# A change to a kernel

A Trainium2 kernel in raw Bass. Each change is traced through the code before it is run; then its result is given, and at the end why.

## The inputs

From the reference program:

~~~python
kernel_name = 'mk_gnn_resnorm_d1_gnn_r8_d41a4d'
_drawn_inputs = setup_inputs
def setup_inputs(seed: int=0):
    np.random.seed(seed)
    _w = jnp.asarray
    def _rec_inputs():
        import jax
        import jax.numpy as jnp
        _gk = jax.random.key(seed)
        x = -0.0001978 + 0.9998 * jax.random.normal(jax.random.fold_in(_gk, 1), (12500, 64), jnp.float32)
        _s = jax.random.randint(jax.random.fold_in(_gk, 2), (100000,), 0, 12500, jnp.int32)
        _d = jax.random.randint(jax.random.fold_in(_gk, 3), (100000,), 0, 12500, jnp.int32)
        _loop = jnp.arange(12500, dtype=jnp.int32)
        src = jnp.concatenate([_s, _d, _loop])
        dst = jnp.concatenate([_d, _s, _loop])
        _o = jnp.argsort(dst, stable=True)
        src = src[_o]
        dst = dst[_o]
        edge_attr_64 = 5.93493e-05 + 1.00006 * jax.random.normal(jax.random.fold_in(_gk, 11), (212500, 64), jnp.float32)
        return (x, src, dst, edge_attr_64)
    x, src, dst, edge_attr_64 = _rec_inputs()
    def _L0_gnn_setup():
        import jax, jax.numpy as jnp
        import numpy as np
        N = 12500
        E = 150000
        D = 64
        def leaky_relu(x, slope=0.2):
            return jnp.where(x >= 0, x, slope * x)
        key = jax.random.key(seed)
        ks = jax.random.split(key, 10)
        indices = jax.random.randint(ks[0], (2, E), 0, N, dtype=jnp.int64)
        features = jax.random.normal(ks[1], (N, D), dtype=jnp.float32)
        e_r = jax.random.normal(ks[2], (E, D), dtype=jnp.float32)
        s = 1.0 / np.sqrt(D)
        W1_w = jax.random.normal(ks[3], (D, D), dtype=jnp.float32) * s
        W1_b = jax.random.normal(ks[4], (D,), dtype=jnp.float32) * s
        W2_w = jax.random.normal(ks[5], (D, D), dtype=jnp.float32) * s
        W2_b = jax.random.normal(ks[6], (D,), dtype=jnp.float32) * s
        Watt_w = jax.random.normal(ks[7], (D, D), dtype=jnp.float32) * s
        Watt_b = jax.random.normal(ks[8], (D,), dtype=jnp.float32) * s
        return {'indices': indices, 'features': features, 'e_r': e_r, 'num_nodes': N, 'W1_w': W1_w, 'W1_b': W1_b, 'W2_w': W2_w, 'W2_b': W2_b, 'Watt_w': Watt_w, 'Watt_b': Watt_b}
    _L0_gnn_all = _L0_gnn_setup()
    _L0_gnn_in = {k: v for k, v in _L0_gnn_all.items() if k in ('W1_w', 'W1_b', 'W2_w', 'W2_b', 'Watt_w', 'Watt_b')}
    del _L0_gnn_all
    return {'x': x, 'src': src, 'dst': dst, 'edge_attr_64': edge_attr_64, 'L0_gnn_W1_w': _L0_gnn_in['W1_w'], 'L0_gnn_W1_b': _L0_gnn_in['W1_b'], 'L0_gnn_W2_w': _L0_gnn_in['W2_w'], 'L0_gnn_W2_b': _L0_gnn_in['W2_b'], 'L0_gnn_Watt_w': _L0_gnn_in['Watt_w'], 'L0_gnn_Watt_b': _L0_gnn_in['Watt_b']}
def setup_inputs(seed=0):
    import zlib
    import numpy as np
    out = dict(_drawn_inputs(seed))
    spreads = {}
    factors = {'L0_gnn_Watt_b': 4.767}
    for name, (base, spread) in spreads.items():
        noise = np.random.default_rng([zlib.crc32(name.encode()), seed]).standard_normal(out[name].shape)
        drawn = base * np.exp(spread * noise) if base else spread * noise
        out[name] = jnp.asarray(drawn.astype(out[name].dtype))
    for name, factor in factors.items():
        out[name] = (out[name] * factor).astype(out[name].dtype)
    return out
~~~

## The kernel

This version passes the check below. Parts that the changes do not touch are left out, as marked.

~~~python
from collections import namedtuple
from contextlib import ExitStack
import concourse.bass as bass
from concourse import mybir
ALU = mybir.AluOpType
ACT = mybir.ActivationFunctionType
AX = mybir.AxisListType
F32 = mybir.dt.float32
BF16 = mybir.dt.bfloat16
I32 = mybir.dt.int32
P = 128
TILES = 15
CHUNK = 4
BUFS = 4
SEARCH_ROW = 1700
STEP = 8
PIECES = 4
MASKED = float(2 ** 100)
FAR = MASKED
LOWEST = -3.0e38
SLOPE = 0.2
EPS_ALPHA = 1e-9
EPS_NORM = 1e-5
Block = namedtuple("Block", "n four two fours twos known")
def at_block(turn, k):
    return Block(turn * BUFS + k, k % BUFS, k % 2, turn + k // BUFS, turn * 2 + k // 2, isinstance(turn, int))
def gnn_layer(nc, x, src, dst, edge_attr, w1, b1, w2, b2, watt, batt, out):
    N, D = x.shape
    E, = src.shape
    BLOCKS = (N + P - 1) // P
    LAST = BLOCKS - 1
    LAST_NODES = N - LAST * P
    W = TILES * P
    WINDOWS = (E + W - 1) // W
    FINAL = WINDOWS - 1
    ROWS = E // SEARCH_ROW
    CHUNKS = [range(a, min(a + CHUNK, TILES)) for a in range(0, TILES, CHUNK)]
    NC = len(CHUNKS)
    PIECE_CHUNKS = [range(a, min(a + 2, NC)) for a in range(0, NC, 2)]
    NP = len(PIECE_CHUNKS)
    ROW = 2 * P
    STEPS = [range(a, min(a + STEP, BLOCKS)) for a in range(0, BLOCKS, STEP)]
    EARLY_STEPS = [(w, c) for w in range(2) for c in range(NC)]
    HEAD_STEPS = len(STEPS) + len(EARLY_STEPS)
    CHECK_STEP, FALLS_STEP, BRANCH_STEP = 5, 9, 10
    PIECE = STEP * (len(STEPS) // PIECES)
    TURNS = (FINAL - 2) // BUFS
    EARLY = LAST - 4
    DEVIATED = [(0, EARLY), (EARLY, LAST), (LAST, BLOCKS)]
    POOLED = [(0, EARLY // 2), (EARLY // 2, EARLY)]
    NORMED = [(EARLY, LAST), (LAST, BLOCKS)]
    SCALE = D ** -0.5
    LANES = ROWS
    STATE = D + 2
    assert BLOCKS * P + P >= N + LANES and (BLOCKS - (PIECES - 1) * PIECE) * STATE <= TILES * (2 * D + 1)
    assert D == 64 and ROWS * SEARCH_ROW == E and BLOCKS % 2 == 0 and TURNS * BUFS + 1 < FINAL
    assert (BLOCKS - (PIECES - 1) * PIECE) * D <= TILES * (2 * D + 1) and BUFS == PIECES
    assert BLOCKS <= P and ROWS <= P and W <= E and LAST_NODES > 0 and NP == 2
    with ExitStack() as ctx:
        def sb(name, shape, dt=F32):
            return ctx.enter_context(nc.sbuf_tensor(name, shape, dt))
        def bank(name, dt=F32):
            return ctx.enter_context(nc.psum_tensor(name, [P, 512 * 4 // mybir.dt.size(dt)], dt))
        def sem(name):
            return ctx.enter_context(nc.semaphore(name))
        def by_chunk(name):
            return [sem(f"{name}_{c}") for c in range(NC)]
        def by_piece(name):
            return [sem(f"{name}_{p}") for p in range(NP)]
        table = nc.dram_tensor("table", (N, 2 * D), F32, kind="Internal").ap()
        state = nc.dram_tensor("state", (BLOCKS * P + P, STATE), F32, kind="Internal").ap()
# ... lines 72 to 113 left out
        xw = [sb(f"xw{k}", [P, D]) for k in range(BUFS)]
# ... lines 115 to 144 left out
        z1 = sb("z1", [P, D])
# ... lines 146 to 158 left out
        def by_partition(t):
            return t[0:LAST * P, :].rearrange("(p b) d -> p b d", p=P)
        falling = hotT[0][:, :, :].rearrange("p g n -> p (g n)")[:, 0:SEARCH_ROW - 1]
        taken = [0]
        def part(width, dt=F32):
            taken[0] += width
            view = spare[0:LANES, taken[0] - width:taken[0]]
            return view if dt is F32 else view.bitcast(dt)
# ... lines 167 to 178 left out
        ps_acc = bank("ps_acc")
# ... lines 180 to 221 left out
        gathered = [[sem(f"gathered{k}_{c}") for c in range(NC)] for k in range(BUFS)]
        row_in = [sem(f"row_in{k}") for k in range(2)]
        h_in = [sem(f"h_in{k}") for k in range(2)]
        xw_in = [sem(f"xw_in{k}") for k in range(BUFS)]
# ... lines 226 to 248 left out
        summed = by_piece("summed")
        h_neigh_done = sem("h_neigh_done")
        sp_done = sem("sp_done")
        spT_ps = sem("spT_ps")
        spT_sb = sem("spT_sb")
        out_ps = sem("out_ps")
        y_done = sem("y_done")
        own = {name: sem(f"dve_{name}") for name in
               ("rel", "base", "score", "fwd", "bwd", "row", "gap", "first", "last",
                "sum", "den", "rden", "z1", "z2", "y", "bn", "aggr", "rstd", "own")}
        g_lower_set, g_fresh = scored[0], scored[1]
        g_in = edge_in[0], row_in[0], row_in[1]
        g_got = gathered[2][0:3]
        g_put = gathered[3][0]
        g_back = edge_in[1]
        g_added, g_tanh_done = added[0], tanh_done[0]
        g_wide, g_wide_ps = runs_done, rows_ps
        g_args, g_exps = arg_done, weights_done[0]
        g_sent_done, g_sums_ps, g_new_done = row_done, back_ps, hot_ps[0]
        g_own = own["rel"]
        std_ready = sem("std_ready")
        rstd_ready = sem("rstd_ready")
        centred = sem("centred")
        normed = sem("normed")
        pool_centred = sem("pool_centred")
        pool_normed = sem("pool_normed")
        stored = sem("stored")
        block = ctx.enter_context(nc.Block())
        def head_shape(s):
            if s < len(STEPS):
                return P, len(STEPS[s]) * D
            return D, len(CHUNKS[EARLY_STEPS[s - len(STEPS)][1]]) * P
        def pipeline(e, step):
            def turn(t, k):
                step(*(at_block(t, k + j) for j in (-3, -2, -1, 0, 1, 2)))
            for k in range(-1, BUFS):
                turn(0, k)
            with e.Fori(1, TURNS) as t:
                for k in range(BUFS):
                    turn(t, k)
            for k in range(TURNS * BUFS, WINDOWS + 3):
                turn(0, k)
        def exists(b):
            return not b.known or 0 <= b.n < WINDOWS
        def carried(b):
            return not b.known or 0 < b.n < FINAL
        def edge_at(b):
            return E - W if b.known and b.n == FINAL else b.n * W
        def follows(b, n):
            return not b.known or b.n >= n
        def cols(c):
            return CHUNKS[c][0], CHUNKS[c][-1] + 1
        def piece(p):
            return CHUNKS[PIECE_CHUNKS[p][0]][0], CHUNKS[PIECE_CHUNKS[p][-1]][-1] + 1
        def expanded(g):
            k = g % (2 * CHUNK)
            return ps_hd[g // (2 * CHUNK)][:, k * D:(k + 1) * D]
        def node_rows(t, b, a, z):
            return t[:, bass.ds(b.n, 1), a:z].rearrange("p a d -> p (a d)")
        def normalise(e, a, z, centred, normed, count):
            y = hx[:, a:z, 0:D]
            e.tensor_tensor(y, y, stats[:, a:z, 0:1].to_broadcast([P, z - a, D]), ALU.subtract).then_inc(centred, 1)
            e.wait_ge(centred, count)
            e.tensor_tensor(y, y, rstd[:, a:z].rearrange("p (b a) -> p b a", a=1).to_broadcast([P, z - a, D]),
                            ALU.mult).then_inc(normed, 1)
        def is_general(e):
            e.wait_ge(windows_ready, 1)
            return e.value_load(general_i[0:1, 0:1], min_val=0, max_val=2 * E) > 0
        def piece_blocks(e, body):
            for k in range(PIECES):
                a, z = k * PIECE, (k + 1) * PIECE if k < PIECES - 1 else BLOCKS
                with e.Fori(0, z - a) as i:
                    body(Block(i + a, 0, 0, 0, 0, False), k, i)
        @block.sync
        def _(sp):
            def load_x(k):
                a, z = k * PIECE, (k + 1) * PIECE if k < PIECES - 1 else LAST
                sp.dma_start(x_piece[k][:, 0:z - a, :], by_partition(x)[:, a:z, :]).then_inc(x_in[k], 16)
# ... lines 327 to 339 left out
            for tile, vector in ((b1_bc, b1), (b2_bc, b2)):
                sp.dma_start(tile[:, :], vector.rearrange("(a d) -> a d", a=1).to_broadcast([P, D]))\
                    .then_inc(bias_in, 16)
            def load_indices(b):
                o = edge_at(b)
                for tile, vector in ((src_i[b.four], src), (dst_i[b.four], dst)):
                    sp.dma_start(tile[:, :], vector[bass.ds(o, W)].rearrange("(p g) -> p g", g=TILES))\
                        .then_inc(index_in[b.four], 16)
            sp.wait_ge(old_set, 1)
            sp.dma_start(out[N - P:N, :], y_old[:, :]).then_inc(stored, 16)
# ... lines 350 to 356 left out
            def base_at(b):
                return sp.value_load(base_i[0:1, b.n:b.n + 1] if b.known else base_i[0:1, bass.ds(b.n, 1)],
                                     min_val=0, max_val=N - P)
            def load_edges(b):
                sp.dma_start(edge[b.two][:, :, :],
                             edge_attr[bass.ds(edge_at(b), W), :].rearrange("(p g) d -> p g d", g=TILES))\
                    .then_inc(edge_in[b.two], 16)
# ... lines 364 to 379 left out
            def load_h(b, n):
                sp.dma_start(hw[b.two][:, :], table[bass.ds(n, P), 0:D]).then_inc(h_in[b.two], 16)
            def load_nodes(b, n):
                sp.dma_start(xw[b.four][:, :], x[bass.ds(n, P), :]).then_inc(xw_in[b.four], 16)
            def store_nodes(b, n):
                sp.wait_ge(stored, 16 * (b.n + 1))
                sp.wait_ge(y_done, b.n + 1)
                sp.dma_start(out[bass.ds(n, P), :], y_out[b.two][:, :]).then_inc(stored, 16)
                if b.known and b.n == FINAL - 1:
                    sp.wait_ge(stored, 16 * (FINAL + 1))
                    sp.dma_start(y_old[:, :], out[N - P:N, :]).then_inc(old_in, 16)
            def step(third, before, prev, b, nxt, ahead):
                stores_at = base_at(third) if exists(third) else None
                nodes_at = base_at(b) if exists(b) else None
                h_at = base_at(ahead) if exists(ahead) and follows(ahead, 2) else None
                if exists(nxt):
                    if follows(nxt, 2):
                        sp.wait_ge(consts, 5)
                        sp.wait_ge(scored[NC - 1], nxt.n - 1)
                    load_edges(nxt)
                if exists(b):
                    if follows(b, 2):
                        sp.wait_ge(consts, 5)
                        sp.wait_ge(ids_set, b.n - 1)
                    load_row(b)
                    if follows(b, BUFS):
                        sp.wait_ge(consts, 5)
                        sp.wait_ge(y_done, b.n - (BUFS - 1))
                    load_nodes(b, nodes_at)
                if exists(ahead) and follows(ahead, 2):
                    sp.wait_ge(consts, 5)
                    sp.wait_ge(h_left_set, ahead.n - 1)
                    load_indices(ahead)
                    load_h(ahead, h_at)
                if exists(third):
                    store_nodes(third, stores_at)
            def general_tile(t):
                sp.wait_ge(g_put, (t + 1) * 16)
                sp.dma_start(g_edge, edge_attr.rearrange("(p c) d -> p c d", p=LANES)[:, bass.ds(t, 1), :]
                             .rearrange("p c d -> p (c d)")).then_inc(g_in[0], 16)
                for k, tile, vector in ((1, g_src, src), (2, g_dst, dst)):
                    sp.dma_start(tile, vector.rearrange("(p c) -> p c", p=LANES)[:, bass.ds(t, 1)],
                                 allow_slow_non_contiguous=True).then_inc(g_in[k], 16)
            with sp.If(is_general(sp)):
                with sp.Fori(0, E // LANES) as t:
                    general_tile(t)
                sp.wait_ge(g_put, (E // LANES + 1) * 16)
                for k in range(PIECES):
                    a, z = k * PIECE, (k + 1) * PIECE if k < PIECES - 1 else LAST
# ... lines 429 to 431 left out
                def store(a, z):
                    sp.dma_start(by_partition(out)[:, a:z, :], hx[:, a:z, 0:D])\
                        .then_inc(stored, 16)
# ... lines 435 to 443 left out
            with sp.Else():
                sp.wait_ge(table_out, 16 * (len(STEPS) + 1))
                for n in range(2):
                    load_h(at_block(0, n), base_at(at_block(0, n)))
                pipeline(sp, step)
                sp.wait_ge(stored, 16 * (WINDOWS + 1))
        @block.gpsimd
        def _(pool):
            pool.memset(watt2[:, :], 0.0).then_inc(consts, 1)
            pool.memset(x_piece[PIECES - 1][:, LAST - (PIECES - 1) * PIECE, :], 0.0).then_inc(consts, 1)
            pool.iota(number_i[:, :], pattern=[[0, 1]], base=0, channel_multiplier=1).then_inc(consts, 1)
            pool.memset(ident[:, :], 0.0).then_inc(consts, 1)
            pool.wait_ge(consts, 4)
            pool.affine_select(out=ident[:, :], in_=ident[:, :], compare_op=ALU.not_equal, fill=1.0,
                               base=0, pattern=[[-1, P]], channel_multiplier=1).then_inc(consts, 1)
            for b in (at_block(0, n) for n in range(2)):
                pool.wait_ge(index_in[b.four], 32)
                for c, tiles in enumerate(CHUNKS):
                    for g in tiles:
                        pool.indirect_dma_start(got[b.four][:, g, D:2 * D], None, x,
                                                bass.IndirectOffsetOnAxis(ap=src_i[b.four][:, g:g + 1], axis=0))\
                            .then_inc(gathered[b.four][c], 16)
            pool.wait_ge(consts, 5)
            def gather(third, before, prev, b, nxt, ahead):
                if not exists(b) or not follows(b, 2):
                    return
                freed, loaded = b.n - (BUFS - 1), (b.fours + 1) * 32
                if not b.known:
                    freed, loaded = pool.to_reg(freed), pool.to_reg(loaded)
                    pool.wait_ge(consts, 5)
                pool.wait_ge(index_in[b.four], loaded)
                for c, tiles in enumerate(CHUNKS):
                    if c % 2 == 0 and follows(b, BUFS):
                        pool.wait_ge(consts, 5)
                        pool.wait_ge(summed[c // 2], freed)
                    for g in tiles:
                        pool.indirect_dma_start(got[b.four][:, g, 0:2 * D], None, table,
                                                bass.IndirectOffsetOnAxis(ap=src_i[b.four][:, g:g + 1], axis=0))\
                            .then_inc(gathered[b.four][c], 16)
            def general_tile(t):
                def rows(k, tile, source, index):
                    pool.indirect_dma_start(tile, None, source, bass.IndirectOffsetOnAxis(ap=index, axis=0),
                                            bounds_check=source.shape[0] - 1, oob_is_err=True).then_inc(g_got[k], 16)
                loads, tiles = pool.to_reg((t + 1) * 16), pool.to_reg(t + 1)
                pool.wait_ge(consts, 5)
                pool.wait_ge(g_in[1], loads)
                pool.wait_ge(g_in[2], loads)
                rows(0, g_source, table, g_src)
                rows(1, g_target, table, g_dst)
                rows(2, g_old, state, g_dst)
                pool.wait_ge(consts, 5)
                pool.wait_ge(g_new_done, tiles)
                pool.indirect_dma_start(state, bass.IndirectOffsetOnAxis(ap=g_to, axis=0), g_new, None,
                                        bounds_check=state.shape[0] - 1, oob_is_err=True).then_inc(g_put, 16)
            with pool.If(is_general(pool)):
                pool.wait_ge(table_out, 16 * (len(STEPS) + 1))
# ... lines 500 to 505 left out
                pool.dma_start(state.rearrange("(p c) d -> p c d", p=P),
                               state_piece[0][:, 0:1, :].to_broadcast([P, BLOCKS + 1, STATE])).then_inc(g_put, 16)
                pool.wait_ge(g_put, 16)
                with pool.Fori(0, E // LANES) as t:
                    general_tile(t)
                pool.wait_ge(rstd_ready, 1)
                for k, (a, z) in enumerate(POOLED):
                    normalise(pool, a, z, pool_centred, pool_normed, k + 1)
            with pool.Else():
                pool.wait_ge(table_out, 16 * (len(STEPS) + 1))
                pipeline(pool, gather)
        @block.scalar
        def _(act):
            def load_indices(b):
                o = edge_at(b)
                for tile, vector in ((src_i[b.four], src), (dst_i[b.four], dst)):
                    act.dma_start(tile[:, :], vector[bass.ds(o, W)].rearrange("(p g) -> p g", g=TILES))\
                        .then_inc(index_in[b.four], 16)
            for n in range(2):
                load_indices(at_block(0, n))
            act.dma_start(batt_bc[:, :], batt.rearrange("(a d) -> a d", a=1).to_broadcast([P, D])).then_inc(batt_in, 16)
            act.dma_start(rows_i[0:ROWS, :], dst.rearrange("(r c) -> r c", r=ROWS)).then_inc(rows_in, 16)
            act.dma_start(next_first[0:ROWS - 1, :], dst.rearrange("(r c) -> r c", r=ROWS)[1:ROWS, 0:1],
                          allow_slow_non_contiguous=True).then_inc(next_in, 16)
            act.wait_ge(w_ps, 1)
            act.activation(watt2T[:, :], ps_misc[:, 0:P], ACT.Copy).then_inc(w_sb, 1)
            def copy_xT(s):
                p, n = head_shape(s)
                act.wait_ge(xT_ps, s + 1)
                if s >= 2:
                    act.wait_ge(h_ps, s - 1)
                act.activation(xT[s % 2][0:p, 0:n], ps_hd[s % 2][0:p, 0:n], ACT.Copy).then_inc(xT_sb, 1)
            def place_x(k):
                act.wait_ge(x_in[k], 16 if k < PIECES - 1 else 32)
                a, z = k * PIECE, (k + 1) * PIECE if k < PIECES - 1 else BLOCKS
                act.activation(hx[:, a:z, D:2 * D], x_piece[k][:, :, :], ACT.Copy).then_inc(x_set, 1)
            for s in range(HEAD_STEPS):
                copy_xT(s)
                if s % (PIECE // STEP) == 0 and s // (PIECE // STEP) < PIECES:
                    place_x(s // (PIECE // STEP))
            act.wait_ge(w_ps, 2)
            act.activation(w12T[:, :], ps_misc[:, 0:D], ACT.Copy).then_inc(w_sb, 1)
            def copy_hot(b, p):
                a, z = piece(p)
                act.wait_ge(hot_ps[p], b.n + 1)
                if follows(b, 2):
                    act.wait_ge(hd_ready[p], b.n - 1)
                ps = ps_hot[p][:, 0:(z - a) * P].rearrange("p (g e) -> p g e", e=P)
                if p == NP - 1:
                    if follows(b, BUFS):
                        act.wait_ge(carry_ps, b.n - (BUFS - 1))
                    act.activation(sel[b.four][:, :], ps[:, z - a - 1, P - 1:P], ACT.Copy, bias=1.0, scale=-1.0)
                act.activation(hotT[b.two][:, a:z, :], ps, ACT.Copy, bias=1.0, scale=-1.0).then_inc(hot_sb[p], 1)
            def split_h(b, part):
                if part == 0:
                    act.wait_ge(h_in[b.two], (b.twos + 1) * 16)
                    if follows(b, 2):
                        act.wait_ge(hd_ready[NP - 1], b.n - 1)
                    act.activation(h3[b.two][:, 0, :], hw[b.two][:, :], ACT.Copy, scale=SCALE).then_inc(h_high, 1)
                else:
                    act.wait_ge(h_left_set, b.n + 1)
                    act.activation(h3[b.two][:, 1, :], h_left[:, :], ACT.Copy).then_inc(h_mid, 1)
            def tanh(b, c):
                a, z = cols(c)
                act.wait_ge(added[c], b.n + 1)
                act.activation(edge[b.two][:, a:z, :], edge[b.two][:, a:z, :], ACT.Tanh).then_inc(tanh_done[c], 1)
            def set_ids(b):
                act.wait_ge(index_in[b.four], (b.fours + 1) * 32)
                if follows(b, 1):
                    act.wait_ge(arg_done, b.n)
                ids = dst_i[b.four][:, 0:TILES]
                act.activation(here[:, :], ids, ACT.Copy, scale=FAR)
                act.activation(away[:, :], ids, ACT.Copy, scale=-FAR).then_inc(here_set, 1)
                act.wait_ge(here_set, b.n + 1)
                act.activation(from_first[:, :], ids, ACT.Identity, bias=here[:, 0:1], scale=-FAR)
                act.activation(from_last[:, :], ids, ACT.Identity, bias=away[:, TILES - 1:TILES], scale=FAR)
                act.wait_ge(row_in[b.two], (b.twos + 1) * 32)
                act.activation(row_here[:, :], row_i[b.two][:, :], ACT.Copy, scale=FAR).then_inc(ids_set, 1)
            def weigh(b, p):
                if p == 0:
                    act.wait_ge(arg_done, b.n + 1)
                if follows(b, 1):
                    act.wait_ge(summed[p], b.n)
                if p == 0 and carried(b):
                    if follows(b, 2):
                        act.wait_ge(summed[NP - 1], b.n)
                    act.activation(carry_weight[:, :], carry_arg[:, :], ACT.Exp)
                for g in range(*piece(p)):
                    last = act.activation(weight[:, g, :], hot[b.four][:, g, :], ACT.Exp,
                                          bias=arg[:, g:g + 1], scale=-MASKED)
                last.then_inc(weights_done[p], 1)
            def copy_sum_prod(b):
                act.wait_ge(spT_ps, b.n + 1)
                act.activation(sum_prodT[:, :], m_spT, ACT.Copy).then_inc(spT_sb, 1)
            def deviation(b):
                act.wait_ge(own["aggr"], b.n + 1)
                act.activation(std1[:, :], mean_var[:, 1:2], ACT.Sqrt, bias=eps_col[:, 0:1]).then_inc(std_set, 1)
            def copy_carry(b):
                act.wait_ge(carry_ps, b.n + 1)
                act.activation(carry_row[:, :], m_carry, ACT.Copy).then_inc(carry_sb, 1)
            def deviations(k):
                a, z = DEVIATED[k]
                act.wait_ge(y_done, z)
                act.activation(std[:, a:z], stats[:, a:z, 1], ACT.Sqrt, bias=eps_col[:, 0:1]).then_inc(std_ready, 1)
            def step(third, before, prev, b, nxt, ahead):
                if exists(b):
                    tanh(b, 0)
                    tanh(b, 1)
                if exists(nxt):
                    split_h(nxt, 0)
                    copy_hot(nxt, 0)
                if exists(prev):
                    weigh(prev, 0)
                if exists(b):
                    tanh(b, 2)
                if exists(nxt):
                    split_h(nxt, 1)
                    copy_hot(nxt, 1)
                if exists(prev):
                    weigh(prev, 1)
                if exists(before):
                    copy_sum_prod(before)
                if exists(prev) and carried(prev):
                    copy_carry(before)
                if exists(third):
                    deviation(third)
                if exists(b):
                    tanh(b, 3)
                    set_ids(b)
            def general_tile(t):
                act.wait_ge(g_added, t + 1)
                act.activation(g_edge, g_edge, ACT.Tanh).then_inc(g_tanh_done, 1)
                act.wait_ge(g_args, t + 1)
                act.activation(g_prob, g_arg, ACT.Exp)
                act.activation(g_keep, g_fade, ACT.Exp).then_inc(g_exps, 1)
            with act.If(is_general(act)):
                with act.Fori(0, E // LANES) as t:
                    general_tile(t)
                piece_blocks(act, lambda b, k, i: copy_sum_prod(b))
# ... lines 645 to 649 left out
        def _(pe):
# ... lines 651 to 653 left out
            def transpose_x(s):
                if s % (PIECE // STEP) == 0 and s // (PIECE // STEP) < PIECES:
                    k = s // (PIECE // STEP)
                    pe.wait_ge(x_in[k], 16 if k < PIECES - 1 else 32)
# ... lines 658 to 666 left out
            def transpose_early(s):
                w, c = EARLY_STEPS[s - len(STEPS)]
                pe.wait_ge(gathered[w][c], 16 * len(CHUNKS[c]))
                pe.wait_ge(xT_sb, s - 1)
                for k, g in enumerate(CHUNKS[c]):
                    last = pe.transpose(ps_hd[s % 2][0:D, k * P:(k + 1) * P], got[w][:, g, D:2 * D], ident[:, :])
                last.then_inc(xT_ps, 1)
# ... lines 674 to 705 left out
            def transpose_hot(b, p):
                pe.wait_ge(hot_built[PIECE_CHUNKS[p][-1]], b.n + 1)
                if follows(b, 1):
                    pe.wait_ge(hot_sb[p], b.n)
                for g in range(*piece(p)):
                    k = g - piece(p)[0]
                    last = pe.transpose(ps_hot[p][:, k * P:(k + 1) * P],
                                        hot[b.four][:, g, :], ident16[:, :])
                last.then_inc(hot_ps[p], 1)
# ... lines 715 to 726 left out
            def lay_rows(b):
                pe.wait_ge(consts, 5)
                pe.wait_ge(runs_done, b.n + 1)
                if follows(b, 1):
                    pe.wait_ge(row_done, b.n)
                for k in range(2):
                    last = pe.transpose(ps_row[0:1, k:ROW:2], part_max[:, k * (TILES - 1):k * (TILES - 1) + 1],
                                        ident[:, :])
                last.then_inc(rows_ps, 1)
            def lay_back(b):
                pe.wait_ge(consts, 5)
                pe.wait_ge(row_done, b.n + 1)
                if follows(b, 1):
                    pe.wait_ge(arg_done, b.n)
                for k in range(2):
                    last = pe.transpose(m_back[:, k:k + 1], row_max[b.two][0:1, k:ROW:2], ident[0:1, 0:1])
                last.then_inc(back_ps, 1)
            def sum_edges(b, p):
                if p == 0:
                    if follows(b, 1):
                        pe.wait_ge(own["sum"], b.n)
                    if follows(b, 2):
                        pe.wait_ge(own["z1"], b.n - 1)
                pe.wait_ge(weights_done[p], b.n + 1)
                for g in range(*piece(p)):
                    if g == TILES - 1 and carried(b):
                        pe.wait_ge(consts, 5)
                        pe.wait_ge(carry_sb, b.n)
                        pe.matmul(a_sum[0:1, :], carry_weight[:, :], carry_row[:, :], start=False, stop=False)
                    last = pe.matmul(a_sum, weight[:, g, :], got[b.four][:, g, D:2 * D + 1],
                                     start=(g == 0), stop=(g == TILES - 1))
                last.then_inc(summed[p], 1)
            def take_carry(b):
                pe.wait_ge(own["sum"], b.n + 1)
                pe.matmul(m_carry, sel[b.four][:, :], sums[:, :], start=True, stop=True).then_inc(carry_ps, 1)
            def transpose_sum_prod(b):
                pe.wait_ge(sp_done, b.n + 1)
                pe.transpose(m_spT, sum_prod[:, :], ident[:, :]).then_inc(spT_ps, 1)
            def dense(b):
                pe.wait_ge(spT_sb, b.n + 1)
                pe.matmul(a_out, sum_prodT[:, :], w12T[:, :], start=True, stop=True).then_inc(out_ps, 1)
            pe.wait_ge(ones_set, BUFS)
            pe.wait_ge(w_sb, 2)
            pe.wait_ge(numbers_set, 1)
            pe.wait_ge(h_sb, HEAD_STEPS)
            pe.transpose(row_iota, numbers, ident16[:, :]).then_inc(iota_ps, 1)
            def step(third, before, prev, b, nxt, ahead):
                if exists(third):
                    dense(third)
                if exists(b):
                    expand(b, 0)
                if exists(prev):
                    lay_rows(prev)
# ... lines 780 to 786 left out
                if exists(prev):
                    sum_edges(prev, 0)
                if exists(before):
                    transpose_sum_prod(before)
                if exists(prev) and carried(prev):
                    take_carry(before)
                if exists(prev):
                    sum_edges(prev, 1)
            def general_tile(t):
                pe.wait_ge(g_wide, t + 1)
                pe.transpose(ps_hd[0][0:LANES, 0:LANES], g_dst_wide, ident[0:LANES, 0:LANES])
                pe.transpose(ps_hd[1][0:LANES, 0:LANES], g_score_wide, ident[0:LANES, 0:LANES])\
                    .then_inc(g_wide_ps, 1)
                pe.wait_ge(g_sent_done, t + 1)
                pe.matmul(ps_sc[0][0:LANES, 0:D + 1], g_same, g_sent, start=True, stop=True).then_inc(g_sums_ps, 1)
            def general_block(b, k, i):
                pe.matmul(a_sum, ident[:, :], state_piece[k][:, bass.ds(i, 1), 0:D + 1].rearrange("p a d -> p (a d)"),
                          start=True, stop=True).then_inc(summed[NP - 1], 1)
                transpose_sum_prod(b)
                dense(b)
                pe.wait_ge(own["z1"], b.n + 1)
            with pe.If(is_general(pe)):
                with pe.Fori(0, E // LANES) as t:
# ... lines 810 to 815 left out
        def _(dve):
            done = [0]
            def link(ins):
                done[0] += 1
                ins.then_inc(dve_c, 1)
                dve.wait_ge(dve_c, done[0])
# ... lines 822 to 864 left out
            def choose():
                dve.wait_ge(head_ps, 1)
                link(dve.tensor_tensor(general[:, :], over[:, :], a_falls, ALU.add))
                dve.tensor_copy(general_i[:, :], general[:, :])
                link(dve.tensor_copy(base_all[:, :], a_bases))
                link(dve.tensor_scalar(valid[:, :], number[:, :], float(N - P), base_all[:, WINDOWS:WINDOWS + 1],
                                       ALU.add, ALU.is_ge))
                dve.tensor_scalar(invalid[:, :], valid[:, :], -1.0, 1.0, ALU.mult, ALU.add).then_inc(windows_ready, 1)
            def step_h(s):
                a, z = STEPS[s][0], STEPS[s][-1] + 1
                dve.wait_ge(h_ps, s + 1)
                dve.tensor_tensor(hx[:, a:z, 0:D], ps_sc[s % 2][:, 0:(z - a) * D].rearrange("p (b d) -> p b d", d=D),
                                  batt_bc[:, :].rearrange("p (a d) -> p a d", a=1).to_broadcast([P, z - a, D]),
                                  ALU.add).then_inc(h_sb, 1)
            def step_early(s):
                w, c = EARLY_STEPS[s - len(STEPS)]
                a, z = cols(c)
                dve.wait_ge(h_ps, s + 1)
                dve.tensor_tensor(got[w][:, a:z, 0:D], ps_sc[s % 2][:, 0:(z - a) * D].rearrange("p (b d) -> p b d", d=D),
                                  batt_bc[:, :].rearrange("p (a d) -> p a d", a=1).to_broadcast([P, z - a, D]),
                                  ALU.add).then_inc(h_sb, 1)
# ... lines 886 to 901 left out
            def chain(name, ins, b):
                ins.then_inc(own[name], 1)
                dve.wait_ge(own[name], b.n + 1)
            def place(b):
                dve.wait_ge(index_in[b.four], (b.fours + 1) * 32)
                if follows(b, 1):
                    dve.wait_ge(hot_built[NC - 1], b.n)
                column = base_all[:, b.n:b.n + 1] if b.known else base_all[:, bass.ds(b.n, 1)]
                chain("base", dve.tensor_copy(base[:, :], column), b)
                chain("rel", dve.tensor_scalar(
                    dst_rel[:, :, :], dst_i[b.four][:, :].rearrange("p (g a) -> p g a", a=1).to_broadcast([P, TILES, 2]),
                    base[:, 0:1], None, ALU.subtract), b)
# ... lines 914 to 926 left out
            def build_hot(b, c):
                a, z = cols(c)
                if c == 0 and follows(b, BUFS):
                    dve.wait_ge(weights_done[NP - 1], b.n - (BUFS - 1))
                dve.tensor_tensor(
                    hot[b.four][:, a:z, :].rearrange("p g (n a) -> p g n a", a=2),
                    row_iota.rearrange("p (z n a) -> p z n a", z=1, a=2).to_broadcast([P, z - a, P // 2, 2]),
                    dst_rel[:, a:z, :].rearrange("p g (z a) -> p g z a", z=1).to_broadcast([P, z - a, P // 2, 2]),
                    ALU.not_equal).then_inc(hot_built[c], 1)
            def add(b, c):
                a, z = cols(c)
                if c == 0:
                    dve.wait_ge(edge_in[b.two], (b.twos + 1) * 16)
                dve.wait_ge(gathered[b.four][c], (b.fours + 1) * (16 * (z - a)))
                dve.tensor_tensor(edge[b.two][:, a:z, :], edge[b.two][:, a:z, :], got[b.four][:, a:z, 0:D],
                                  ALU.add).then_inc(added[c], 1)
            def dot(b, c):
                a, z = cols(c)
                dve.wait_ge(consts, 5)
                dve.wait_ge(tanh_done[c], b.n + 1)
                dve.wait_ge(hd_ready[c // 2], b.n + 1)
                for k, g in enumerate(CHUNKS[c]):
                    last = dve.tensor_tensor_reduce(
                        out=edge[b.two][:, g, :], in0=edge[b.two][:, g, :],
                        in1=expanded(g), scale=1.0, scalar=0.0,
                        op0=ALU.mult, op1=ALU.add, accum_out=raw[b.two][:, g:g + 1])
                last.then_inc(scored[c], 1)
            def finish_scores(b):
                dve.wait_ge(scored[NC - 1], b.n + 1)
                chain("score", dve.scalar_tensor_tensor(out=score[:, :], in0=raw[b.two][:, :], scalar=SLOPE,
                                                        in1=raw[b.two][:, :], op0=ALU.mult, op1=ALU.max), b)
# ... lines 958 to 962 left out
            def scan_row(b):
                dve.wait_ge(rows_ps, b.n + 1)
                initial = row_max[1 - b.two][:, ROW - 1:ROW] if carried(b) else LOWEST
                chain("row", dve.tensor_tensor_scan(ps_row[0:1, 0:ROW], row_gap[:, 0:ROW], ps_row[0:1, 0:ROW], initial,
                                                    ALU.add, ALU.max), b)
                dve.tensor_tensor_scan(row_max[b.two][:, ROW - 1::-1], row_gap[:, ROW:0:-1], ps_row[0:1, ROW - 1::-1],
                                       LOWEST, ALU.add, ALU.max).then_inc(row_done, 1)
            def exponents(b):
                dve.wait_ge(back_ps, b.n + 1)
                chain("first", dve.scalar_tensor_tensor(out=first_max[:, :], in0=from_first[:, :], scalar=m_back[:, 0:1],
                                                        in1=part_max[:, :], op0=ALU.add, op1=ALU.max), b)
                chain("last", dve.scalar_tensor_tensor(out=edge_max[:, :], in0=from_last[:, :], scalar=m_back[:, 1:2],
                                                       in1=first_max[:, :], op0=ALU.add, op1=ALU.max), b)
                if carried(b):
                    dve.scalar_tensor_tensor(out=carry_arg[:, :], in0=row_max[1 - b.two][:, ROW - 1:ROW],
                                             scalar=row_gap[:, 0:1], in1=row_max[b.two][:, 0:1],
                                             op0=ALU.add, op1=ALU.subtract)
                dve.tensor_tensor(arg[:, 0:TILES], score[:, 0:TILES], edge_max[:, :], ALU.subtract).then_inc(arg_done, 1)
            def set_gaps(b):
                dve.wait_ge(ids_set, b.n + 1)
                dve.wait_ge(arg_done, b.n)
                dve.tensor_tensor(gap[:, 1:TILES], here[:, 0:TILES - 1], here[:, 1:TILES], ALU.subtract)
                chain("gap", dve.tensor_tensor(row_gap[:, 0:ROW], row_here[:, 0:ROW], row_here[:, 1:ROW + 1],
                                               ALU.subtract), b)
            def neighbours(b, xb):
                dve.wait_ge(summed[NP - 1], b.n + 1)
                chain("sum", dve.tensor_copy(sums[:, :], a_sum), b)
                chain("den", dve.tensor_scalar(den[:, :], sums[:, D:D + 1], EPS_ALPHA, None, ALU.add), b)
                chain("rden", dve.reciprocal(rden[:, :], den[:, :]), b)
                dve.tensor_scalar(h_neigh[:, :], sums[:, 0:D], rden[:, 0:1], None, ALU.mult)\
                    .then_inc(h_neigh_done, 1)
                dve.wait_ge(h_neigh_done, b.n + 1)
                dve.tensor_tensor(sum_prod[:, 0:D], h_neigh[:, :], xb, ALU.add)
                dve.tensor_tensor(sum_prod[:, D:2 * D], h_neigh[:, :], xb, ALU.mult).then_inc(sp_done, 1)
            def activated(b):
                dve.wait_ge(own["z1"], b.n + 1)
                chain("z2", dve.scalar_tensor_tensor(out=z2[:, :], in0=z1[:, :], scalar=SLOPE, in1=z1[:, :],
                                                     op0=ALU.mult, op1=ALU.max), b)
            def add_bias(b):
                dve.wait_ge(out_ps, b.n + 1)
                dve.tensor_tensor(z1[:, :], a_out, b12[:, :], ALU.add).then_inc(own["z1"], 1)
            def moments(b):
                dve.bn_stats(bn6[:, :], y_new[:, :]).then_inc(own["bn"], 1)
                dve.wait_ge(consts, 5)
                dve.wait_ge(own["bn"], b.n + 1)
                chain("aggr", dve.bn_aggr(mean_var[:, :], bn6[:, :]), b)
            def finish_nodes(b):
                activated(b)
                chain("y", dve.tensor_tensor(y_new[:, :], xw[b.four][:, :], z2[:, :], ALU.add), b)
                moments(b)
            def normalise_nodes(b):
                dve.wait_ge(std_set, b.n + 1)
                chain("rstd", dve.reciprocal(rstd1[:, :], std1[:, :]), b)
                if b.known and b.n == FINAL:
                    chain("own", dve.tensor_scalar(y_own[:, :], y_new[:, :], mean_var[:, 0:1], rstd1[:, 0:1],
                                                   ALU.subtract, ALU.mult), Block(0, 0, 0, 0, 0, True))
                    chain("own", dve.tensor_scalar(y_own[:, :], y_own[:, :], valid[:, 0:1], None, ALU.mult),
                          Block(1, 0, 0, 0, 0, True))
                    dve.wait_ge(old_in, 16)
                    dve.scalar_tensor_tensor(out=y_out[b.two][:, :], in0=y_old[:, :], scalar=invalid[:, 0:1],
                                             in1=y_own[:, :], op0=ALU.mult, op1=ALU.add).then_inc(y_done, 1)
                    return
                if follows(b, 2):
                    dve.wait_ge(consts, 5)
                    dve.wait_ge(stored, 16 * b.n)
                dve.tensor_scalar(y_out[b.two][:, :], y_new[:, :], mean_var[:, 0:1], rstd1[:, 0:1],
                                  ALU.subtract, ALU.mult).then_inc(y_done, 1)
            def invert(k):
                a, z = DEVIATED[k]
                dve.wait_ge(std_ready, k + 1)
                dve.reciprocal(rstd[:, a:z], std[:, a:z]).then_inc(rstd_ready, 1)
            def normalise_part(k):
                invert(k + 1)
                dve.wait_ge(rstd_ready, k + 2)
                normalise(dve, *NORMED[k], centred, normed, k + 1)
            def step(third, before, prev, b, nxt, ahead):
# ... lines 1039 to 1044 left out
                if exists(nxt):
                    place(nxt)
                    build_hot(nxt, 0)
                    build_hot(nxt, 1)
                if exists(b):
                    add(b, 1)
                    dot(b, 0)
                if exists(nxt):
                    build_hot(nxt, 2)
                    build_hot(nxt, 3)
                if exists(prev):
                    exponents(prev)
                if exists(third):
                    add_bias(third)
                if exists(nxt):
                    split_h(nxt, 0)
                if exists(third):
                    finish_nodes(third)
                if exists(b):
                    add(b, 2)
                    dot(b, 1)
                if exists(before):
                    dve.wait_ge(xw_in[before.four], (before.fours + 1) * 16)
                    neighbours(before, xw[before.four][:, :])
                if exists(nxt):
                    split_h(nxt, 1)
                if exists(b):
                    add(b, 3)
                    dot(b, 2)
                if exists(third):
                    normalise_nodes(third)
                if exists(b):
                    dot(b, 3)
                    set_gaps(b)
            LINKS = 19
            def general_tile(t):
                links = [0]
                def own_next(ins):
                    links[0] += 1
                    ins.then_inc(g_own, 1)
                    dve.wait_ge(g_own, t * LINKS + links[0])
                dve.wait_ge(g_in[2], (t + 1) * 16)
                own_next(dve.tensor_copy(g_dst_f, g_dst))
                own_next(dve.tensor_copy(g_dst_wide, g_dst_f.to_broadcast([LANES, LANES])))
                dve.wait_ge(g_in[0], (t + 1) * 16)
                for k in range(3):
                    dve.wait_ge(g_got[k], (t + 1) * 16)
                dve.tensor_tensor(g_edge, g_edge, g_source[:, 0:D], ALU.add).then_inc(g_added, 1)
                dve.wait_ge(g_tanh_done, t + 1)
                own_next(dve.tensor_tensor(g_edge, g_edge, g_target[:, 0:D], ALU.mult))
                own_next(dve.tensor_reduce(g_raw, g_edge, AX.X, ALU.add))
                own_next(dve.tensor_scalar(g_scaled, g_raw, SCALE, None, ALU.mult))
                own_next(dve.scalar_tensor_tensor(out=g_score, in0=g_scaled, scalar=SLOPE, in1=g_scaled,
                                                  op0=ALU.mult, op1=ALU.max))
                dve.tensor_copy(g_score_wide, g_score.to_broadcast([LANES, LANES])).then_inc(g_wide, 1)
                dve.wait_ge(g_wide_ps, t + 1)
                own_next(dve.tensor_scalar(g_same, ps_hd[0][0:LANES, 0:LANES], g_dst_f, None, ALU.is_equal))
                own_next(dve.tensor_scalar(g_far, ps_hd[0][0:LANES, 0:LANES], g_dst_f, -MASKED,
                                           ALU.not_equal, ALU.mult))
                own_next(dve.tensor_tensor(g_far, g_far, ps_hd[1][0:LANES, 0:LANES], ALU.add))
                own_next(dve.tensor_reduce(g_most, g_far, AX.X, ALU.max))
                own_next(dve.tensor_tensor(g_new[:, D + 1:D + 2], g_most, g_old[:, D + 1:D + 2], ALU.max))
                own_next(dve.tensor_tensor(g_arg, g_score, g_new[:, D + 1:D + 2], ALU.subtract))
                dve.tensor_tensor(g_fade, g_old[:, D + 1:D + 2], g_new[:, D + 1:D + 2], ALU.subtract)\
                    .then_inc(g_args, 1)
                own_next(dve.tensor_tensor(g_before, g_same, g_lower, ALU.mult))
                own_next(dve.tensor_reduce(g_earlier, g_before, AX.X, ALU.max))
                own_next(dve.tensor_tensor(g_rise, g_slot, g_dst_f, ALU.subtract))
                own_next(dve.tensor_tensor(g_move, g_rise, g_earlier, ALU.mult))
                own_next(dve.tensor_tensor(g_scaled, g_dst_f, g_move, ALU.add))
                own_next(dve.tensor_copy(g_to, g_scaled))
                dve.wait_ge(g_exps, t + 1)
                dve.tensor_copy(g_sent[:, D:D + 1], g_prob)
                dve.tensor_scalar(g_sent[:, 0:D], g_source[:, D:2 * D], g_prob, None, ALU.mult)\
                    .then_inc(g_sent_done, 1)
                own_next(dve.tensor_scalar(g_new[:, 0:D + 1], g_old[:, 0:D + 1], g_keep, None, ALU.mult))
                dve.wait_ge(g_sums_ps, t + 1)
                dve.tensor_tensor(g_new[:, 0:D + 1], g_new[:, 0:D + 1], ps_sc[0][0:LANES, 0:D + 1], ALU.add)\
                    .then_inc(g_new_done, 1)
                assert links[0] == LINKS, links
            def general_block(b, k, i):
                neighbours(b, node_rows(hx, b, D, 2 * D))
                add_bias(b)
                activated(b)
                chain("y", dve.tensor_tensor(y_new[:, :], node_rows(hx, b, D, 2 * D), z2[:, :], ALU.add), b)
                dve.tensor_copy(node_rows(hx, b, 0, D), y_new[:, :])
                moments(b)
                dve.tensor_copy(node_rows(stats, b, 0, 2), mean_var[:, :]).then_inc(y_done, 1)
# ... lines 1133 to 1145 left out
_INS = ['x', 'src', 'dst', 'edge_attr_64', 'L0_gnn_W1_w', 'L0_gnn_W1_b', 'L0_gnn_W2_w', 'L0_gnn_W2_b',
        'L0_gnn_Watt_w', 'L0_gnn_Watt_b']
def kernel(**inputs):
# ... lines 1149 to 1153 left out
    for name in _INS:
        a = _np.ascontiguousarray(inputs[name])
        arrays[f"in_{name}"] = a
        args.append(nc.dram_tensor(f"in_{name}", a.shape, mybir.dt.from_np(a.dtype), kind="ExternalInput").ap())
    args.append(nc.dram_tensor("out_0", arrays["in_x"].shape, F32, kind="ExternalOutput").ap())
# ... lines 1159 to 1162 left out
~~~

## The check

Each version is built for the chip and then run in the instruction-level simulator with its race detector on. The run must end, and the outputs must be finite and agree with the reference within bounds. A version can fail by a data race, a semaphore race, a deadlock, NaN or inf, wrong values, a read of memory that it has not written, or a refusal by the build. The simulator fills memory that was never written with NaN and refuses most reads of bytes that still belong to an earlier tile. The race detector takes semaphore waits and drains, with what follows from them, as order. Queue order serves between TensorE's matmuls and transposes, except in the row-tile case below; on another engine it does not order a compute instruction's write after an earlier compute instruction's read, whatever the distance. It also counts as data races, when nothing orders them, two engines on one PSUM bank and 32-partition quadrant, reads included; two matmuls from different row tiles of one tiling mode into one bank and quadrant; and two Pool instructions in which different Q7 cores both read or both write the same 16 partitions, the cores being counted from each operand's start partition. A wait on an engine's compute instruction covers its earlier compute instructions. Most reads of SBUF or PSUM bytes last written under another tensor's name are refused, padding included.

## Change 1, to the kernel above

~~~diff
--- before.py
+++ after.py
@@ -12,6 +12,7 @@
 TILES = 15
 CHUNK = 4
 BUFS = 4
+FIRST = 3
 SEARCH_ROW = 1700
 STEP = 8
 PIECES = 4
@@ -40,7 +41,7 @@
     NP = len(PIECE_CHUNKS)
     ROW = 2 * P
     STEPS = [range(a, min(a + STEP, BLOCKS)) for a in range(0, BLOCKS, STEP)]
-    EARLY_STEPS = [(w, c) for w in range(2) for c in range(NC)]
+    EARLY_STEPS = [(w, c) for w in range(FIRST) for c in range(NC)]
     HEAD_STEPS = len(STEPS) + len(EARLY_STEPS)
     CHECK_STEP, FALLS_STEP, BRANCH_STEP = 5, 9, 10
     PIECE = STEP * (len(STEPS) // PIECES)
@@ -258,8 +259,8 @@
                 "sum", "den", "rden", "z1", "z2", "y", "bn", "aggr", "rstd", "own")}
         g_lower_set, g_fresh = scored[0], scored[1]
         g_in = edge_in[0], row_in[0], row_in[1]
-        g_got = gathered[2][0:3]
-        g_put = gathered[3][0]
+        g_got = gathered[3][0:3]
+        g_put = gathered[3][3]
         g_back = edge_in[1]
         g_added, g_tanh_done = added[0], tanh_done[0]
         g_wide, g_wide_ps = runs_done, rows_ps
@@ -294,6 +295,8 @@
             return not b.known or 0 < b.n < FINAL
         def edge_at(b):
             return E - W if b.known and b.n == FINAL else b.n * W
+        def final(b):
+            return b.known and b.n == FINAL
         def follows(b, n):
             return not b.known or b.n >= n
         def cols(c):
@@ -409,7 +412,8 @@
                 if exists(ahead) and follows(ahead, 2):
                     sp.wait_ge(consts, 5)
                     sp.wait_ge(h_left_set, ahead.n - 1)
-                    load_indices(ahead)
+                    if follows(ahead, FIRST):
+                        load_indices(ahead)
                     load_h(ahead, h_at)
                 if exists(third):
                     store_nodes(third, stores_at)
@@ -456,7 +460,7 @@
             pool.wait_ge(consts, 4)
             pool.affine_select(out=ident[:, :], in_=ident[:, :], compare_op=ALU.not_equal, fill=1.0,
                                base=0, pattern=[[-1, P]], channel_multiplier=1).then_inc(consts, 1)
-            for b in (at_block(0, n) for n in range(2)):
+            for b in (at_block(0, n) for n in range(FIRST)):
                 pool.wait_ge(index_in[b.four], 32)
                 for c, tiles in enumerate(CHUNKS):
                     for g in tiles:
@@ -465,7 +469,7 @@
                             .then_inc(gathered[b.four][c], 16)
             pool.wait_ge(consts, 5)
             def gather(third, before, prev, b, nxt, ahead):
-                if not exists(b) or not follows(b, 2):
+                if not exists(b) or not follows(b, FIRST):
                     return
                 freed, loaded = b.n - (BUFS - 1), (b.fours + 1) * 32
                 if not b.known:
@@ -521,7 +525,7 @@
                 for tile, vector in ((src_i[b.four], src), (dst_i[b.four], dst)):
                     act.dma_start(tile[:, :], vector[bass.ds(o, W)].rearrange("(p g) -> p g", g=TILES))\
                         .then_inc(index_in[b.four], 16)
-            for n in range(2):
+            for n in range(FIRST):
                 load_indices(at_block(0, n))
             act.dma_start(batt_bc[:, :], batt.rearrange("(a d) -> a d", a=1).to_broadcast([P, D])).then_inc(batt_in, 16)
             act.dma_start(rows_i[0:ROWS, :], dst.rearrange("(r c) -> r c", r=ROWS)).then_inc(rows_in, 16)
@@ -623,13 +627,16 @@
                     copy_hot(nxt, 1)
                 if exists(prev):
                     weigh(prev, 1)
+                if final(b):
+                    set_ids(b)
+                    tanh(b, 3)
                 if exists(before):
                     copy_sum_prod(before)
                 if exists(prev) and carried(prev):
                     copy_carry(before)
                 if exists(third):
                     deviation(third)
-                if exists(b):
+                if exists(b) and not final(b):
                     tanh(b, 3)
                     set_ids(b)
             def general_tile(t):
@@ -764,6 +771,8 @@
                 pe.transpose(m_spT, sum_prod[:, :], ident[:, :]).then_inc(spT_ps, 1)
             def dense(b):
                 pe.wait_ge(spT_sb, b.n + 1)
+                if final(b):
+                    pe.wait_ge(own["z1"], b.n)
                 pe.matmul(a_out, sum_prodT[:, :], w12T[:, :], start=True, stop=True).then_inc(out_ps, 1)
             pe.wait_ge(ones_set, BUFS)
             pe.wait_ge(w_sb, 2)
@@ -1054,6 +1063,10 @@
                     build_hot(nxt, 3)
                 if exists(prev):
                     exponents(prev)
+                if final(before):
+                    dve.wait_ge(out_ps, third.n + 1)
+                    dve.wait_ge(xw_in[before.four], (before.fours + 1) * 16)
+                    neighbours(before, xw[before.four][:, :])
                 if exists(third):
                     add_bias(third)
                 if exists(nxt):
@@ -1063,7 +1076,7 @@
                 if exists(b):
                     add(b, 2)
                     dot(b, 1)
-                if exists(before):
+                if exists(before) and not final(before):
                     dve.wait_ge(xw_in[before.four], (before.fours + 1) * 16)
                     neighbours(before, xw[before.four][:, :])
                 if exists(nxt):
@@ -1071,11 +1084,13 @@
                 if exists(b):
                     add(b, 3)
                     dot(b, 2)
-                if exists(third):
+                if exists(third) and not final(b):
                     normalise_nodes(third)
                 if exists(b):
                     dot(b, 3)
                     set_gaps(b)
+                if exists(third) and final(b):
+                    normalise_nodes(third)
             LINKS = 19
             def general_tile(t):
                 links = [0]
~~~

### Trace

**1. Hunks in order.**
- `FIRST = 3`; `EARLY_STEPS` runs w over 0..2, so `HEAD_STEPS` is 13 + 12 = 25 (was 21).
- `g_got` becomes `gathered[3][0:3]`, `g_put` becomes `gathered[3][3]`.
- `final(b)` is added: known and n == `FINAL`.
- SP skips `load_indices(ahead)` for window 2.
- Pool gathers x early into `got[2]` and skips window 2 in `gather`; ACT loads indices for three windows.
- ACT at b = `FINAL` does `set_ids` and `tanh(b, 3)` before `copy_sum_prod`, `copy_carry` and `deviation`.
- PE `dense(FINAL)` also waits on `own["z1"]`.
- DVE runs `neighbours(FINAL)` before `add_bias(third)`, and `normalise_nodes(third)` at b = `FINAL` last.

**2. Constants.** E = 212500 and W = 1920 give WINDOWS = 111 and FINAL = 110; TURNS = 27. The Fori covers window positions 4..107; 108..113 are known. So `final` is a Python bool, false inside the Fori, and 110 is always seen as known. Steps: b=110 has third/before/prev = 107/108/109; b=111 has 108/109/110; b=112 has before=110, third=109; b=113 has third=110.

**3. Indices of window 2: loaded once, by one queue?** ACT's loop gives `index_in[2]` 32. SP at ahead=2 skips it by `follows(ahead, FIRST)` but keeps `load_h`. SP's next load into slot 2 is ahead=6, after `h_left_set` reaches 5. DVE's window-4 split follows window 2's `place`, `add` and `set_gaps` in its stream, and those rest on `ids_set` and `gathered[2]`. So every wait for 32 is past before the 64 can begin. Closed.

**4. Data of window 2.** Pool writes `got[2][:, g, D:2 * D]` from x, 16 per tile. PE waits `16 * len(CHUNKS[c])`, that is 64, 64, 64, 48; DVE writes columns 0:D. `add(2, c)` wants (0+1)·16·(z−a), the same counts. In `gather`, b=2 returns, b=3 waits 32 on `index_in[3]`, and b=6 waits `summed` at 3 before reusing slot 2. Could `add(2, ..)` read h too soon? PE passes `pe.wait_ge(h_sb, HEAD_STEPS)` with 25 before any pipeline step, and `dot(0, 0)` on DVE waits `hd_ready`, which that PE work feeds. Those waits order all of step_early's writes before `add(2, ..)`.

**5. Head shapes and reuse.** `head_shape`, `copy_xT`, `transpose_early` and `step_early` take s and w generically: [64, 512] in `xT`, at most 4·64 = 256 columns in `ps_sc`. `place_x` still fires at s = 0, 3, 6, 9. The body of `project` and the DVE head loop are left out. So are the declarations of `got` and `x_piece`: whether anything else shares `got[2]` during the head cannot be read from the lines.

**6. General-path semaphores.** The early gathers now leave `gathered[2]` at 64, so `g_got` could not stay there; `gathered[3][0:3]` and `[3][3]` are untouched by the head. Is four entries enough? NC is 4. The four are distinct and start at zero, as `(t + 1) * 16` needs.

**7. ACT at b=110: a cycle?** `set_ids(110)` needs `arg_done` 110, from `exponents(109)`, already needed by `weigh(109, 0)`. `tanh(110, 3)` needs `added[3]` 111. DVE reaches `add(110, 3)` after `add_bias(107)` (dense(107), fed by ACT in step 109), `neighbours(108)` (`summed[1]` 109, PE step 109) and `dot(110, 1)`. None of these needs ACT work now placed behind `tanh(110, 3)`. `dot(110, 3)` then gets its tanh, and `normalise_nodes(107)` waits for `deviation(107)`, which follows `copy_carry(108)`. PE's `take_carry(108)` needs only `own["sum"]` 109. No cycle.

**8. Orders that ACT's old sequence supplied.** `tanh(110, 3)` no longer implies that `copy_sum_prod(108)` and `copy_carry(108)` are done. Can `lay_back(110)` write `m_back` while ACT still reads the other m_ views? PE's `sum_edges(109, 1)` in step 110 waits `carry_sb` at 109, the increment of `copy_carry(108)`; a wait covers ACT's earlier copy as well. `lay_back(110)` comes later on PE. Closed there. `here` and `row_here` are overwritten after `arg_done` 110, which follows `set_gaps(109)` on DVE; `from_first` and `from_last` were read before that increment.

**9. Deferred `normalise_nodes(107)`.** It reads `y_new` and `mean_var`; `finish_nodes(108)` rewrites them in step 111 on the same engine, where queue order does not suffice. Between them `exponents(110)` runs `chain("first", ...)`, whose wait covers earlier DVE work. SP's `load_nodes(110)` needs only `y_done` 107, so it is not held. `y_out` is guarded by `stored` at 16·107.

**10. `neighbours(110)` ahead of `add_bias(109)`, b=112.** The wait is `out_ps` 110, that is dense(109). Dense(109) needs `spT_sb` 110 from ACT in step 111, which needs `sp_done` 110 from `neighbours(109)`, step 111. It can be met. Does it cover `sum_prod`? The transpose of 109 precedes dense(109) on PE, so its read is over. It also keeps DVE's read of `a_sum` away from dense(109)'s write of `a_out`, should they share a bank; the Trainium skill's PSUM page counts collisions by bank and quadrant, not by address. `summed[1]` 111 comes from step 111. The `sums`, `rden` and `h_neigh` rewrites sit behind the earlier `h_neigh_done` and `sp_done` links.

**11. What PE may now do meanwhile.** `sp_done` 111 comes before `add_bias(109)`, so `transpose_sum_prod(110)` may write `m_spT` while DVE reads `a_out`. Same bank? The definitions are left out, but in ordinary steps PE starts `sum_edges(prev, 1)` into `a_sum` with no wait for ACT's copy of `m_spT`, so `m_spT` cannot share the accumulator's bank in the passing version. `a_out` does look tied to `a_sum`: `sum_edges` waits `z1`. Dense(110) could overwrite `a_out`, but it waits `own["z1"]` at 110, the increment of `add_bias(109)`. ACT's `sum_prodT` rewrite follows `spT_ps` 111, which is after dense(109) on PE.

**12. Step 113.** `add_bias(110)` waits `out_ps` 111; z1's old reader is closed by `chain("z2")`. `take_carry(109)` and `copy_carry(109)` are both absent, since `carried(110)` is false. `neighbours(110)` is skipped at its old place by `not final(before)`, so it runs once. `mean_var` is rewritten after `std_set` 110 was waited for.

**13. Forecast.** No fault follows from the lines. The riskiest new access is `neighbours(110)` beside PE's last dense products, closed by `dve.wait_ge(out_ps, third.n + 1)` and `pe.wait_ge(own["z1"], b.n)`. What stays open is the unseen placement of `got[2]` during the head; a shared tile there would show as a data race. The version is expected to pass.

Verdict before the run: it passes the check (chance of passing: 77 in 100).

### Result

The version passed the check. It also gave the right result on a Trainium2 chip.

## Why change 1 passed

A near version failed with a data race:

~~~text
PsumBankConflict: PSUM bank conflict (core 0): DVE READ(ps_acc) and the earlier PE WRITE(ps_acc) both use PSUM bank 5, partitions 0-31, and nothing orders them: the earlier instruction is PE instruction #9400 and engine DVE is only synchronized with PE instructions through #9399.
Prior Instruction I-3932 :  PE Matmult wait:S[spT_sb]>=110 out=[dt.float32@ps_acc_set+256:[[512, 128], [1, 64]]] in=[dt.float32@w12T_set:[[64, 128], [1, 64]], dt.float32@sum_prodT_set:[[128, 128], [1, 128]]] start_tensor_calc=True stop_tensor_calc=True tile_size=(128, 128) tile_position=(0, 0)  update:S[out_ps]++1
[cut]
~~~

From that version to this one:

~~~diff
--- before.py
+++ after.py
@@ -772,4 +772,6 @@
             def dense(b):
                 pe.wait_ge(spT_sb, b.n + 1)
+                if final(b):
+                    pe.wait_ge(own["z1"], b.n)
                 pe.matmul(a_out, sum_prodT[:, :], w12T[:, :], start=True, stop=True).then_inc(out_ps, 1)
             pe.wait_ge(ones_set, BUFS)
@@ -1063,4 +1065,5 @@
                     exponents(prev)
                 if final(before):
+                    dve.wait_ge(out_ps, third.n + 1)
                     dve.wait_ge(xw_in[before.four], (before.fours + 1) * 16)
                     neighbours(before, xw[before.four][:, :])
~~~

The weak spot is the drain. At b=112, `neighbours(110)` now runs ahead of `add_bias(109)`, so its copy of `a_sum` precedes the wait in `add_bias` on `out_ps` at 110. Before the change, that wait came first on DVE in every step that has a `third` window, because `neighbours(before, ...)` stood after `add_bias(third)`.

The near version lacked both printed additions. Its message reports a DVE READ of `ps_acc` against a PE matmul that waited `spT_sb` >= 110, which is `dense(109)`, writing `ps_acc` at offset 256, in bank 5. DVE was synchronised only through the PE instruction just before it. The DVE instruction is not printed, but the code leaves `dve.tensor_copy(sums[:, :], a_sum)` in `neighbours(110)`: its wait on `summed[1]` at 111 covers PE through the last matmul of `sum_edges(110, 1)`, which stands just before `dense(109)` on PE.

`dve.wait_ge(out_ps, third.n + 1)` restores the order. The deciding rule, that two engines may not be unordered on one PSUM bank and 32-partition quadrant even at different columns, comes from the message and from the Trainium skill's PSUM page.

The other line guards the following product. `sp_done` 111 now precedes `add_bias(109)`, so `dense(110)` could write `a_out` while it is still being read; `pe.wait_ge(own["z1"], b.n)` waits for 110. No run of a version without only that line is shown.

The trace in hindsight. The forecast was right. Steps 10 and 11 decided it. Step 10 found that the `out_ps` wait at 110 orders the read of `a_sum` after `dense(109)`, and step 11 found that the `z1` wait at 110 holds `dense(110)`.

The near version's message settles the "should they share a bank" of step 10: the `dense(109)` write and the DVE read are both in bank 5. Step 11 inferred that `m_spT` lies in another bank than `a_sum` without its definition, from the order of PE's calls. Step 5 left the placement of `got[2]` open because its declaration is left out; the passing run shows no conflict there.

To carry over. When a DVE read of a PSUM accumulator is moved ahead of another DVE step, check which PE write to the same bank that step's semaphore wait was ordering, and whether the next PE write can now start before the step's own read.
